# A change to a kernel

A Trainium2 kernel in raw Bass. Each change is traced through the code before it is run; then its result is given, and at the end why.

## The inputs

From the reference program:

~~~python
kernel_name = 'mk_macaron_d1_jaxref_r4_9a4957'
~~~

The reference program's inputs, by name, type and shape:

~~~text
L0_attn_x: float32 [4, 1024, 256]
L0_attn_ln_w: float32 [256]
L0_attn_ln_b: float32 [256]
L0_attn_W_in: float32 [256, 1120]
L0_attn_conv_w: float32 [4, 1, 544]
L0_attn_conv_b: float32 [544]
L0_attn_A_log: float32 [64]
L0_attn_Dp: float32 [64]
L0_attn_dt_bias: float32 [64]
L0_attn_rms_w: float32 [512]
L0_attn_W_out: float32 [512, 256]
L0_ffn_router_w: float32 [8, 256]
L0_ffn_w1: float32 [8, 256, 512]
L0_ffn_w2: float32 [8, 512, 256]
~~~

## The kernel

This version passes the check below. Parts that the changes do not touch are left out, as marked.

~~~python
import math
from contextlib import ExitStack
import concourse.bass as bass
from concourse import mybir
F32, F16, U8 = mybir.dt.float32, mybir.dt.float16, mybir.dt.uint8
U32, I32 = mybir.dt.uint32, mybir.dt.int32
ALU = mybir.AluOpType
ACT = mybir.ActivationFunctionType
AX = mybir.AxisListType
ds = bass.ds
P = 128
B, T, D = 4, 1024, 256
E, HID = 8, 512
QT = P // B
NT = B * T // P
# ... lines 16 to 25 left out
DI, DS_, DC, NH = 512, 16, 4, 64
HP = DI // NH
NB = DI // P
C_ID, C_HALF, C_QM, C_IOTA, C_ECAP, C_TAB, C_OCT, C_TOK, C_PAD, C_UNIT = range(10)
# ... lines 30 to 48 left out
    return r * len(PHASES[0]) + i
def settled(r):
    i = [groups for groups, _ in PHASES[r]].index(OLD[r]) + 1
    left = 2 * OLD[r] * GT_ + E - 1 - first_tile(r, i)
    for _, n in PHASES[r][i:-1]:
        left -= min(max(left - E, 0), n)
    return last_first(r) + left
XIN, YB, HB = 8, 3, 3
ROW = 2 * D + 6
SPARE = TILES - 2 * NT
NTAKE = 4
NIDX, NYL = 20, 8
NSTAGE = 8
# ... lines 62 to 68 stand in the diff
         (0.45970457792282104, -0.6549577116966248, 0.5710303783416748),
         (0.5534895062446594, -0.04552553594112396, 0.9979274272918701),
         (0.6860160827636719, 0.692435622215271, 0.5205329060554504))
C_W = [P, P, QT, E, E, NS, NS, 2 * (NT + 1), LT, E + 1]
C_OFF = [sum(C_W[:i]) for i in range(len(C_W) + 1)]
V_LNW, V_LNB, V_CW, V_CB, V_RMS, V_DTB, V_DP, V_AL = range(8)
V_W = [KD, KD, (NB + 1) * DC, NB + 1, NB, NH, NB, NH]
V_OFF = [sum(V_W[:i]) for i in range(len(V_W) + 1)]
def number(r, s):
    return r * TILES + s
def slot_of(r, s):
    return r * LT + s
TILE_AT = {slot_of(r, s): (r, s) for r in range(2) for s in range(TILES)}
# ... lines 82 to 92 left out
    def link(self, ins):
        self.n += 1
        ins.then_inc(self.sem, 1)
        self.eng.wait_ge(self.sem, self.n)
def build(nc, a, out):
    with ExitStack() as ctx:
        def sb(name, shape, dt=F32):
            return ctx.enter_context(nc.sbuf_tensor(name, shape, dt))
        def sem(name):
            return ctx.enter_context(nc.semaphore(name))
        banks = [ctx.enter_context(nc.psum_tensor(f"bank{i}", [P, 512], F32)) for i in range(6)]
        two_banks = ctx.enter_context(nc.psum_tensor("bank67", [P, 1024], F32))
        banks += [two_banks[:, 0:512], two_banks[:, 512:1024]]
        across = two_banks[:, 256:768]
# ... lines 107 to 113 left out
        def const(i, n=None):
            return cst[:, C_OFF[i]:C_OFF[i] + (n or C_W[i])]
        ident = const(C_ID)
# ... lines 117 to 122 left out
        turned_y = nc.dram_tensor("turned_y", (2 * P, DI), F32, kind="Internal").ap()
# ... lines 124 to 127 left out
        def carve(cols, dt=F32, rows=P, of=arena):
# ... lines 129 to 131 left out
            v = of[0:rows, at:at + n]
# ... lines 133 to 195 left out
        bd = carve(NH * B * HP)
        GT = carve(DI)
        xo = [carve(D), sb("xo", [P, D])]
        used[0] = experts_end
        diagD = carve(DI)
        upto = carve(QT * P, F16)
        used[0] = 0
        U = [carve((NB + 1) * B * (QT + DC - 1), of=lake) for p in range(2)]
        cv = [carve((NB + 1) * P, of=lake) for p in range(2)]
        th = carve((NB + 1) * P, of=lake)
        dtx = [carve(DI, of=lake) for p in range(2)]
        dtxw = carve(DI, of=lake)
        yi = [carve(DI, of=lake) for p in range(2)]
        y1 = carve(DI, of=lake)
        yc = carve(DI, of=lake)
        tz = carve(DI, of=lake)
        gz = [carve(DI, of=lake) for p in range(2)]
        G = carve(DI, of=lake)
        wz = sb("wz", [P, KD * DI])
        wx = sb("wx", [P, KD * DI])
        wbc = sb("wbc", [P, KD * P])
        wdt = sb("wdt", [P, KD * NH])
        wo = sb("wo", [P, NB * D])
        vec = sb("vec", [P, V_OFF[-1]])
# ... lines 220 to 227 stand in the diff
        bias = sb("bias", [1, 3 * NH], mybir.dt.bfloat16)
        rest_of_bias = sb("rest_of_bias", [1, NH])
        cmc = [sb(f"cmc{p}", [B * DS_, QT]) for p in range(2)]
        v_ = sb("v_", [P, NH])
        vabs = sb("vabs", [P, NH])
        e_ = sb("e_", [P, NH])
        sq = sb("sq", [P, len(LOG1P) * NH])
        centre = sb("centre", [P, len(LOG1P)])
        q_ = sb("q_", [P, NH])
        a_ = sb("a_", [P, NH])
        dt_ = [sb(f"dt{p}", [P, NH]) for p in range(2)]
        a16 = [sb(f"a16{p}", [P, 2 * NH], F16) for p in range(2)]
        ee = sb("ee", [P, 2 * NH + NH // 2])
        Hs = sb("Hs", [2 * B * DS_, DI // 2])
        hn = sb("hn", [2 * B * DS_, DI // 2])
# ... lines 243 to 245 left out
        def S(name):
            if name not in s:
                s[name] = sem(name)
            return s[name]
# ... lines 250 to 264 left out
        def sync_load(sp):
# ... lines 266 to 268 left out
            def groups_of_x(first, n):
                for g in range(first, first + n):
                    for b in range(B):
# ... lines 272 to 291 left out
        def split_high(act, k):
            n, hi, lo, raw = weight_part(k)
            act.wait_ge(S(f"stage_in{n % NSTAGE}"), 16 * (n // NSTAGE + 1))
            act.activation(hi, raw, ACT.Copy, scale=WSCALE).then_inc(S("high_done"), 1)
        def split_low(dve, k):
            n, hi, lo, raw = weight_part(k)
            dve.wait_ge(S("high_done"), k + 1)
            m = dve.scalar_tensor_tensor(out=lo, in0=raw, scalar=WSCALE, in1=hi, op0=ALU.mult, op1=ALU.subtract)
# ... lines 300 to 302 left out
        def route_dve(dve, r, chain):
            g0 = r * NG
            if r == 0:
# ... lines 306 to 308 left out
                dve.scalar_tensor_tensor(out=by_half[:, :, 1], in0=rw[:, :].rearrange("p (c e) -> p c e", e=E), scalar=WSCALE,
                                         in1=by_half[:, :, 0], op0=ALU.mult, op1=ALU.subtract).then_inc(S("rw_low"), 1)
            def start_count():
                dve.tensor_copy(counted[0][:, :], const(C_ECAP)).then_inc(S("counted"), 1)
            def stats(g):
                if r == 0:
                    dve.wait_ge(S(f"x_in{g}"), 16 * B)
# ... lines 316 to 325 left out
            def norm(g):
                dve.wait_ge(S("rstd"), g0 + g + 1)
                for h in range(2):
                    q = 2 * g0 + pair(g, h)
                    for x in range(2):
                        k = g * GT_ + 2 * h + x
                        m = dve.tensor_scalar(xh[q % 4][:, x * D:(x + 1) * D], Xk(k), row(mv, k, 2)[:, 0:1], row(rstd, k, 1),
                                              ALU.subtract, ALU.mult)
                    m.then_inc(S("xh"), 1)
            def low(g):
                d = drow[g % HG].rearrange("p (j c) -> p j c", c=ROW)
                for h in range(2):
                    q = 2 * g0 + pair(g, h)
                    dve.wait_ge(S("hi"), q + 1)
                    dve.tensor_tensor(d[:, 2 * h:2 * h + 2, D:2 * D], xh[q % 4].rearrange("p (j c) -> p j c", c=D),
                                      d[:, 2 * h:2 * h + 2, 0:D], ALU.subtract).then_inc(S("lo"), 1)
# ... lines 342 to 344 left out
            def choose(g):
# ... lines 346 to 352 left out
                dve.tensor_tensor(dm[g % 2][:, :], top[:, :, 1], top[:, :, 0], ALU.subtract).then_inc(S("dm"), 1)
# ... lines 354 to 357 left out
                chain.link(dve.tensor_tensor(oh[:, :].rearrange("p (c e) -> p c e", e=E),
                                          const(C_IOTA).unsqueeze(1).to_broadcast([P, 2 * GT_, E]),
# ... lines 360 to 363 left out
            def place_rows(g):
# ... lines 365 to 371 left out
                for x in range(2):
                    m = dve.tensor_tensor(pr4[:, :, x], oh4[:, :, x], rk4, ALU.mult)
# ... lines 374 to 380 left out
            def weights_of(g):
# ... lines 382 to 384 left out
                chain.link(dve.tensor_scalar(den[:, :], ed[p][:, :], 1.0, 2.0 * WSCALE, ALU.add, ALU.mult))
                chain.link(dve.reciprocal(wt[:, :, 0], den[:, :]))
                dve.tensor_tensor(wt[:, :, 1], wt[:, :, 0], ed[p][:, :], ALU.mult).then_inc(S("wts"), 1)
            def table(i):
# ... lines 389 to 393 left out
                chain.link(dve.tensor_tensor(cnt[:, 0:E], counted[groups % 2][:, :], const(C_ECAP), ALU.subtract))
# ... lines 395 to 402 left out
                if two:
# ... lines 404 to 406 left out
                    dve.tensor_tensor(avail[:, 0:E], mid[:, :], taken[:, 0:E], ALU.subtract)
                    dve.tensor_tensor(begin[:, E:2 * E], mid[:, :], const(C_UNIT)[:, 0:E], ALU.add)
                    dve.tensor_copy(begin[:, 2 * E:], const(C_UNIT)[:, E:])
                    dve.tensor_tensor(begin[:, 0:E], taken[:, 0:E], const(C_UNIT)[:, 0:E], ALU.add)
                    chain.link(dve.tensor_tensor(avail[:, E:], top, mid[:, :], ALU.subtract))
                else:
                    if groups == OLD[r]:
                        dve.tensor_copy(old[:, :], part)
                    dve.tensor_tensor(begin[:, 0:E + 1], taken[:, :], const(C_UNIT), ALU.add)
                    chain.link(dve.tensor_tensor(avail[:, 0:E], full, taken[:, 0:E], ALU.subtract))
                yield ("table", i, 0)
                tri = below[:, 0:j * j].rearrange("p (a b) -> p a b", b=j)
                index = const(C_TAB)[:, 0:j]
                dve.tensor_tensor(skip[:, 0:j], begin[:, 1:j + 1], begin[:, 0:j], ALU.subtract)
                chain.link(dve.tensor_tensor(tri, index.unsqueeze(2).to_broadcast([P, j, j]),
                                          index.unsqueeze(1).to_broadcast([P, j, j]), ALU.is_ge))
                chain.link(dve.tensor_tensor(tri, tri, avail[:, 0:j].unsqueeze(1).to_broadcast([P, j, j]), ALU.mult))
                dve.tensor_tensor(skip[:, 0:j], skip[:, 0:j], avail[:, 0:j], ALU.subtract)
                chain.link(dve.tensor_reduce(cum[:, 0:j], tri, AX.X, ALU.add))
                pv = past[:, 0:cols * j].rearrange("p (t e) -> p t e", e=j)
                tiles = const(C_TAB)[:, 0:cols]
                chain.link(dve.tensor_tensor(pv, tiles.unsqueeze(2).to_broadcast([P, cols, j]),
                                          cum[:, 0:j].unsqueeze(1).to_broadcast([P, cols, j]), ALU.is_ge))
                chain.link(dve.tensor_tensor(pv, pv, skip[:, 0:j].unsqueeze(1).to_broadcast([P, cols, j]), ALU.mult))
# ... lines 431 to 435 left out
                dve.scalar_tensor_tensor(out=tabi[:, at // 2:(at + cols) // 2], in0=couple[:, :, 1], scalar=float(UNITS),
                                         in1=couple[:, :, 0], op0=ALU.mult, op1=ALU.add)
# ... lines 438 to 441 left out
                chain.link(dve.tensor_tensor(octf[:, 0:cols], e[0:1, :], cst[0:1, C_OFF[C_OCT]:C_OFF[C_OCT] + cols], ALU.mult))
# ... lines 443 to 446 left out
                if not last:
                    chain.link(dve.tensor_scalar(cum[:, 0:j], cum[:, 0:j], float(n), None, ALU.min))
                    for lo in range(0, j, E):
                        chain.link(dve.tensor_tensor(taken[:, 0:E], taken[:, 0:E], cum[:, lo:lo + E], ALU.add))
                        f = 0 if lo else 1
                        chain.link(dve.tensor_tensor(taken[:, f:E], taken[:, f:E], cum[:, lo + f - 1:lo + E - 1], ALU.subtract))
# ... lines 453 to 455 left out
            stats(0)
            stats(1)
            yield ("stats", 1)
            if r:
                dve.wait_ge(S("m_intra"), NT)
            norm(0)
            low(0)
            for g in range(NG):
                ahead = g == 0 or (r == 0 and g == HG)
                if g + 2 < (NG if r else HG + 2):
                    stats(g + 2)
                    yield ("stats", g + 2)
                if g + 1 < NG and not (r == 0 and g == HG):
                    norm(g + 1)
                    yield ("norm", g + 1)
                choose(g)
                yield ("choose", g)
                if r == 0 and g == HG:
                    norm(g + 1)
# ... lines 475 to 490 left out
                if r == 0 and g == HG:
# ... lines 492 to 494 left out
                    for late in range(HG + 2, NG):
                        stats(late)
                    yield ("stats", NG - 1)
# ... lines 498 to 502 left out
        def route_act(act, r):
            g0 = r * NG
            if r == 0:
                act.wait_ge(S("const_in"), 48)
                by_half = rwf[:, :].rearrange("p (c two e) -> p c two e", two=2, e=E)
                act.activation(by_half[:, :, 0], rw[:, :].rearrange("p (c e) -> p c e", e=E), ACT.Copy, scale=WSCALE)\
                    .then_inc(S("rw_high"), 1)
            def turned_rows(g):
                for h in range(2):
# ... lines 512 to 515 left out
                    act.activation(xT[h][:, :], banks[h][:, :].bitcast(F16), ACT.Copy).then_inc(S("xt"), 1)
            def rows(g):
# ... lines 518 to 520 left out
                for h in range(2):
                    q = 2 * g0 + pair(g, h)
                    act.wait_ge(S("xh"), q + 1)
                    act.activation(d[:, 2 * h:2 * h + 2, 0:D], xh[q % 4].rearrange("p (j c) -> p j c", c=D), ACT.Copy)\
                        .then_inc(S("hi"), 1)
                tk = const(C_TOK).rearrange("p (k two) -> p k two", two=2)[:, g * GT_:(g + 1) * GT_]
                act.activation(drow32[g % HG].rearrange("p (j c) -> p j c", c=ROW // 2)[:, :, D:D + 2], tk, ACT.Copy)\
# ... lines 528 to 531 left out
            rows(0)
            turned_rows(0)
            for g in range(NG):
                if g + 1 < NG:
                    rows(g + 1)
                    yield ("rows", g + 1)
# ... lines 538 to 608 left out
        def route_pool(pool, r):
# ... lines 610 to 624 left out
            if r == 0:
# ... lines 626 to 629 left out
                pool.tensor_copy(tail(zrow)[:, 0:2], const(C_TOK)[:, 2 * NT:]).then_inc(S("zrow_set"), 1)
# ... lines 631 to 751 left out
        PE_TURNS = {60: ("turned_norm", 0), 63: ("projected", 0), 69: ("sums", 0), 73: ("turned_norm", 1), 76: ("projected", 1)}
# ... lines 753 to 807 left out
                if s >= 3:
                    down(s - 3)
                if s - 1 in PE_AT[r]:
                    until(routing, PE_AT[r][s - 1])
                if s - 1 in PE_TURNS and r == 0:
                    until(turns, PE_TURNS[s - 1])
        def up_ps(n):
            return banks[6 + n % 2]
        def down_ps(n):
            return banks[4 + n % 2][:, 0:D]
        ACT_AT = ({1: ("rows", 6), 2: ("ratio", 5), 4: ("turned", 6), 8: ("rows", 7), 9: ("ratio", 6), 11: ("turned", 7),
                   14: ("ratio", 7)},
                  {1: ("rows", 5), 2: ("ratio", 4), 4: ("turned", 5), 9: ("rows", 6), 10: ("ratio", 5), 11: ("turned", 6),
                   14: ("rows", 7), 15: ("ratio", 6), 16: ("turned", 7), 19: ("ratio", 7)})
        PADS_AT = (20, 25)
        ACT_TURNS = {44: ("setup",), 50: ("choices", 0), 52: ("choices", 1), 59: ("shifted", 0), 61: ("normed", 0), 64: ("factors", 0),
                     65: ("channels", 0), 70: ("sums", 0), 73: ("shifted", 1), 75: ("normed", 1), 77: ("tanh", 0)}
        def experts_act(act, r, routing, turns=()):
            until(routing, ("turned", 4) if r else ("turned", 5))
            def relu(s):
                n = number(r, s)
                if n == 0:
                    act.wait_ge(S("stage_used"), 4 * NCHUNK)
                act.wait_ge(S("up"), n + 1)
                if n >= 2:
                    act.wait_ge(S("hq"), n - 1)
                act.activation(hr[n % 2][:, :], up_ps(n)[:, :], ACT.Relu, scale=1.0 / WSCALE).then_inc(S("hr"), 1)
                act.wait_ge(S("hr"), n + 1)
                if n >= HB:
                    act.wait_ge(S("down"), n - HB + 1)
                act.activation(hh[n % HB][:, :], hr[n % 2][:, :], ACT.Square).then_inc(S("hh"), 1)
            def yout(s):
                n = number(r, s)
# ... lines 841 to 843 left out
                act.activation(ysb[n % YB][:, :], down_ps(n), ACT.Copy).then_inc(S("ysb"), 1)
# ... lines 845 to 847 left out
                if s >= 2:
                    yout(s - 2)
                if s in ACT_AT[r]:
                    until(routing, ACT_AT[r][s])
                if s in ACT_TURNS and r == 0:
                    until(turns, ACT_TURNS[s])
                if PADS_AT[r] <= s < PADS_AT[r] + E // 2:
                    pads(act, r, [2 * (s - PADS_AT[r]) + 1])
                if r and s >= STORE_AT and (s - STORE_AT) % GT_ == 0:
                    store_rows(act, (s - STORE_AT) // GT_)
        DVE_AT = ({0: ("stats", NG - 1), 1: ("choose", 5), 2: ("low", 6), 4: ("place", 5), 5: ("table", 1, 0), 6: ("table", 1, 2),
                   7: ("norm", 7), 8: ("choose", 6), 9: ("low", 7), 11: ("place", 6), 13: ("choose", 7), 16: ("place", 7),
                   17: ("table", 2, 0), 18: ("table", 2, 1), 19: ("table", 2, 2), 20: None},
                  {0: ("norm", 5), 1: ("choose", 4), 2: ("low", 5), 4: ("place", 4), 5: ("table", 1, 0), 6: ("table", 1, 2),
                   8: ("choose", 5), 9: ("low", 6), 11: ("place", 5), 13: ("choose", 6), 14: ("low", 7), 16: ("place", 6),
                   18: ("choose", 7), 21: ("place", 7), 22: ("table", 2, 0), 23: ("table", 2, 1), 24: ("table", 2, 2), 25: None})
        DVE_TURNS = {42: ("setup",), 55: ("stats", 0), 59: ("norm", 0), 66: ("steps", 0), 67: ("stats", 1), 71: ("norm", 1),
                     72: ("conv", 0, 0), 73: ("conv", 0, 1), 74: ("conv", 0, 2)}
        def experts_dve(dve, r, routing, chain, turns=()):
            def take(s0):
                w = min(NTAKE, TILES - s0)
                if pool_tail(r, s0):
                    dve.wait_ge(S(f"tail_in{slot_of(r, s0) // NTAKE % 2}"), tails_in(r, s0))
                for s in range(s0, s0 + w):
                    if not pool_tail(r, s):
                        dve.wait_ge(S(f"xin_{slot_of(r, s) % XIN}"), rows_in(r, s))
                    was = before(NIDX, r, s)
                    if was:
                        n = number(*was)
                        dve.wait_ge(S(f"yst_{n % YB}"), 16 * (n // YB + 1))
                m = slot_of(r, s0)
                x = tails.rearrange("p (s c) -> p s c", c=3)[:, m % XIN:m % XIN + w]
                pl = place[m // NTAKE % 2]
# ... lines 881 to 883 left out
                chain.link(dve.tensor_tensor(pad, x[:, :, 1], const(C_PAD)[:, s0:s0 + w], ALU.mult))
                dve.tensor_tensor(didx[:, m % NIDX:m % NIDX + w], at, pad, ALU.add).then_inc(S("didx"), 1)
            def low(n):
# ... lines 887 to 889 left out
                dve.tensor_tensor(hq[n % 2][:, :], hr[n % 2][:, :], hr[n % 2][:, :], ALU.mult).then_inc(S("hq"), 1)
# ... lines 891 to 894 left out
                dve.tensor_tensor(hl[n % HB][:, :], hq[n % 2][:, :], hh[n % HB][:, :], ALU.subtract).then_inc(S("hl"), 1)
            until(routing, ("place", 3) if r else ("split",))
            for s in range(TILES):
# ... lines 898 to 902 left out
                if s in DVE_TURNS and r == 0:
                    until(turns, DVE_TURNS[s])
# ... lines 905 to 919 left out
        def combine(dve, k):
            y = yl[k % NYL]
            dve.wait_ge(S(f"yl_{k % NYL}"), 16 * (k // NYL + 1))
            dve.scalar_tensor_tensor(out=Xk(k), in0=y[:, 0:D], scalar=row(wts, 2 * k, 1), in1=Xk(k),
                                     op0=ALU.mult, op1=ALU.add).then_inc(S("xhalf"), 1)
            dve.wait_ge(S("xhalf"), k + 1)
            dve.scalar_tensor_tensor(out=Xk(k), in0=y[:, D:2 * D], scalar=row(wts, 2 * k + 1, 1), in1=Xk(k),
                                     op0=ALU.mult, op1=ALU.add).then_inc(S("yl_used"), 1)
# ... lines 928 to 930 left out
        def store_rows(act, g):
            n = NT // 8
            act.wait_ge(S("yl_used"), n * (g + 1))
            for b in range(B):
# ... lines 935 to 937 left out
        def store_out(act):
            for g in range(len(range(STORE_AT, TILES + 2, GT_)), 8):
                store_rows(act, g)
            act.wait_ge(S("stored"), 16 * B * 8)
# ... lines 942 to 947 left out
        def taps(p, lo, n):
            return U[p][:, :].rearrange("p (j b t) -> p j b t", b=B, t=QT + DC - 1)[:, :, :, lo:lo + n]
# ... lines 950 to 955 left out
        def after(eng, name, count):
            if count > 0:
                eng.wait_ge(S(name), count)
        def inside(k):
            return 0 <= k < NT
        NTAP = (DC - 1) * (NB + 1)
# ... lines 962 to 965 left out
        cb_ps, bt_ps = banks[2][:, P:P + QT], banks[2][:, P + QT:P + QT + B * DS_]
        def by_heads(g):
            return R[:, :].rearrange("p (h t) -> p h t", t=QT)[:, :, g * TG:(g + 1) * TG]
        def mamba_dve(dve, routing, chain):
            dve.wait_ge(S("m_in"), 16 * 6)
            dve.memset(Hs[:, :], 0.0).then_inc(S("m_alog"), 1)
# ... lines 972 to 975 left out
            for n in range(3):
# ... lines 977 to 980 left out
                dve.tensor_tensor(rest_of_bias[:, :], rest_of_bias[:, :], part, ALU.subtract).then_inc(S("m_one"), 1)
            dve.tensor_scalar(negA[:, :], vc(V_AL), A_LOG_MAX, None, ALU.min).then_inc(S("m_alog"), 1)
            for j in range(NB):
                dve.tensor_scalar(wo[:, j * D:(j + 1) * D], wo[:, j * D:(j + 1) * D], vc(V_RMS, j, 1), None, ALU.mult)\
                    .then_inc(S("m_wo"), 1)
            for j in range(NB):
                dve.tensor_scalar(diagD[:, j * P:(j + 1) * P], ident, vc(V_DP, j, 1), 0.5, ALU.mult, ALU.mult)\
                    .then_inc(S("m_wo"), 1)
            yield ("setup",)
            dve.wait_ge(S("m_expA"), 1)
            dve.tensor_scalar(negA[:, :], negA[:, :], -1.0, None, ALU.mult).then_inc(S("m_negA"), 1)
            dve.wait_ge(S("m_negA"), 1)
            def stats(k):
# ... lines 994 to 998 left out
                dve.tensor_scalar(ma[:, 9:10], ma[:, 7:8], 1.0 + EPS, EPS * EPS, ALU.mult, ALU.add).then_inc(S("m_va"), 1)
            def norm(k):
                dve.wait_ge(S("m_ra"), k + 1)
                after(dve, "m_xm", k)
                dve.tensor_scalar(xn[:, :], Xk(k), ma[:, 6:7], ma[:, 11:12], ALU.subtract, ALU.mult).then_inc(S("m_xn"), 1)
                dve.tensor_scalar(ma[:, 12:13], ma[:, 10:11], 1.0, None, ALU.add).then_inc(S("m_shift"), 1)
                dve.scalar_tensor_tensor(out=ma[:, 13:14], in0=ma[:, 6:7], scalar=-1.0, in1=ma[:, 10:11],
                                         op0=ALU.mult, op1=ALU.mult).then_inc(S("m_shift"), 1)
            def steps(k):
                p = k % 2
                for n, (_, _, c) in enumerate(LOG1P):
                    dve.wait_ge(S("m_e"), len(LOG1P) * k + n + 1)
# ... lines 1011 to 1023 stand in the diff
                dve.wait_ge(S("m_Ub"), k + 1)
                for c in range(DC - 1):
                    for j in range(NB + 1):
                        o = cv[p][:, j * P:(j + 1) * P].rearrange("p (b t) -> p b t", t=QT)
                        if c:
                            dve.wait_ge(S("m_tap"), k * NTAP + ((c - 1) * (NB + 1) + j + 1))
                        dve.scalar_tensor_tensor(out=o, in0=taps(p, c, QT)[:, j], scalar=vc(V_CW, j * DC + c, 1), in1=o,
                                                 op0=ALU.mult, op1=ALU.add).then_inc(S("m_tap"), 1)
                    yield ("conv", k, c)
            def silu(k):
                p = k % 2
                dve.wait_ge(S("m_th"), k + 1)
# ... lines 1036 to 1049 stand in the diff
                dve.tensor_tensor(cb[k % 2][:, :], cb_ps, const(C_QM), ALU.mult).then_inc(S("m_cb"), 1)
            def stepped(k):
                p = k % 2
                dve.wait_ge(S("m_xsp"), k + 1)
                dve.tensor_tensor(by_head(dtx[p][:, :]), by_head(banks[4][:, :]), heads(dt_[p][:, :], HP), ALU.mult)\
                    .then_inc(S("m_dtx"), 1)
            def gate_in(k):
                dve.wait_ge(S("m_tz"), k + 1)
                dve.scalar_tensor_tensor(out=gz[k % 2][:, :], in0=tz[:, :], scalar=1.0, in1=banks[3][:, :],
                                         op0=ALU.add, op1=ALU.mult).then_inc(S("m_gz"), 1)
            def carried(k):
                after(dve, "m_car", 16 * k)
                dve.wait_ge(S("m_inter"), k + 1)
                dve.wait_ge(S("m_ee"), k + 1)
                dve.tensor_tensor(by_head(yc[:, :]), by_head(across), heads(ee[:, 0:NH], HP), ALU.mult)\
                    .then_inc(S("m_yi"), 1)
            def weighted(k):
                dve.wait_ge(S("m_ee"), k + 1)
                dve.wait_ge(S("m_dtx"), k + 1)
                dve.tensor_tensor(by_head(dtxw[:, :]), by_head(dtx[k % 2][:, :]), heads(ee[:, NH:2 * NH], HP), ALU.mult)\
                    .then_inc(S("m_dtxw"), 1)
            def faded(k):
# ... lines 1072 to 1074 left out
                by_half = Hs[:, :].rearrange("p (h e) -> p h e", e=HP)
                dve.tensor_tensor(by_half, by_half, ee[:, 2 * NH:].unsqueeze(2).to_broadcast([P, NH // 2, HP]), ALU.mult)\
                    .then_inc(S("m_Hd"), 1)
            def decays(k, g):
# ... lines 1079 to 1081 left out
                dve.tensor_tensor(u, u, cb[k % 2][:, g * TG:(g + 1) * TG].unsqueeze(1).to_broadcast([P, NH, TG]), ALU.mult)\
                    .then_inc(S("m_M"), 1)
            def gate(k):
# ... lines 1085 to 1087 left out
                dve.tensor_tensor(G[:, :], yi[p][:, :], gz[p][:, :], ALU.mult).then_inc(S("m_G"), 1)
            for i in range(FIRST, LAST):
# ... lines 1090 to 1093 left out
                if inside(i + 2):
                    stats(i + 2)
                    yield ("stats", i + 2)
# ... lines 1097 to 1102 left out
                if inside(i + 2):
                    norm(i + 2)
                    yield ("norm", i + 2)
# ... lines 1106 to 1109 left out
                    yield from conv(i + 1)
                if i == NT - 1:
                    until(routing, ("stats", 1))
                if inside(i):
                    gate_in(i)
                if inside(i + 1):
                    silu(i + 1)
                    masked(i + 1)
                    own_batch(i + 1)
                    yield ("masked", i + 1)
                if inside(i + 2):
                    steps(i + 2)
                    yield ("steps", i + 2)
                if inside(i + 1):
                    pairs(i + 1)
                    stepped(i + 1)
                if i == NT - 1:
                    until(routing, ("place", 0))
        def mamba_pool(pool, routing):
            pool.wait_ge(S("m_in"), 16 * 6)
            pool.memset(taps(1, QT, DC - 1), 0.0).then_inc(S("m_zeroed"), 1)
            def deviation(k):
                pool.wait_ge(S("m_va"), k + 1)
                hold(pool, "pool")
                pool.tensor_tensor(ma[:, 10:12], ma[:, 8:10], mhalf[:, 0:2], ALU.pow).then_inc(S("m_ra"), 1)
            def rms(k):
                pool.wait_ge(S("m_ss"), k + 1)
                hold(pool, "pool")
                pool.tensor_scalar(mss[:, 1:2], mss[:, 0:1], 1.0 / DI, 4.0 * EPS, ALU.mult, ALU.add)\
                    .then_inc(S("m_ms"), 1)
                pool.wait_ge(S("m_ms"), k + 1)
                after(pool, "m_x", k)
# ... lines 1142 to 1151 left out
            def add_state(k):
                pool.wait_ge(S("m_hn"), k + 1)
                pool.wait_ge(S("m_Hd"), k + 1)
                pool.dma_start(Hs[:, :], hn[:, :], accum_op=ALU.add).then_inc(S("m_state"), 16)
# ... lines 1156 to 1191 left out
        def mamba_sync(sp):
# ... lines 1193 to 1195 left out
            def spread(k):
# ... lines 1197 to 1200 left out
                for b in range(B):
                    sp.dma_start(bd[b * QT:(b + 1) * QT, b * DI:(b + 1) * DI], dtx[k % 2][b * QT:(b + 1) * QT, :])\
                        .then_inc(S("m_bd"), 16)
            def move(k):
# ... lines 1205 to 1208 left out
                for j in range(4):
                    sp.dma_start(whole.rearrange("(b t) (j c) -> j t b c", b=B, j=4)[j],
                                 y1[j * QT:(j + 1) * QT, :].rearrange("t (b c) -> t b c", b=B)).then_inc(S("m_yw"), 16)
# ... lines 1212 to 1226 left out
        def mamba_act(act, routing):
            act.wait_ge(S("m_in"), 16 * 6)
            act.wait_ge(S("m_alog"), 2)
            act.activation(negA[:, :], negA[:, :], ACT.Exp).then_inc(S("m_expA"), 1)
# ... lines 1231 to 1233 left out
            yield ("setup",)
# ... lines 1235 to 1240 left out
            def sums(k):
                act.wait_ge(S("m_ep"), k + 1)
                after(act, "m_Hd", k)
                act.activation(ee[:, :], sums_ps, ACT.Exp, scale=1.0 / ASCALE).then_inc(S("m_ee"), 1)
            def decays(k, g):
                act.wait_ge(S("m_Lp"), 4 * k + g + 1)
                if g == 0:
                    after(act, "m_intra", k)
                act.activation(by_heads(g), banks[5 - g % 2][:, :].rearrange("p (t h) -> p h t", h=NH), ACT.Exp, scale=1.0 / ASCALE)\
# ... lines 1250 to 1253 left out
            def turned_gate(k):
                act.wait_ge(S("m_GTp"), k + 1)
                after(act, "m_o", k)
                act.activation(GT[:, :], banks[1][:, :], ACT.Copy).then_inc(S("m_GT"), 1)
# ... lines 1258 to 1262 left out
            def shifted(k):
                act.wait_ge(S("m_shift"), 2 * (k + 1))
                act.activation(Xk(k), Xk(k), ACT.Identity, scale=ma[:, 12:13], bias=ma[:, 13:14]).then_inc(S("m_xm"), 1)
            def normed(k):
                act.wait_ge(S("m_xT"), k + 1)
                after(act, "m_z", k - 1)
                for c in range(KD):
                    m = act.activation(xnT[k % 2][:, c * P:(c + 1) * P], banks[0][:, c * P:(c + 1) * P], ACT.Identity,
                                       scale=vc(V_LNW, c, 1), bias=vc(V_LNB, c, 1))
                m.then_inc(S("m_xnT"), 1)
            def out_of_heads(k):
                after(act, "m_yw", 64 * k)
                act.wait_ge(S("m_intra"), k + 1)
                act.activation(y1[:, :].rearrange("t (b r e) -> t r b e", b=B, e=HP),
                               banks[6][:, :].rearrange("t (r b e) -> t r b e", b=B, e=HP), ACT.Copy).then_inc(S("m_y1"), 1)
            def tanh_conv(k):
# ... lines 1279 to 1285 stand in the diff
                after(act, "m_a", 2 * k)
                act.activation(vabs[:, :], v_ps, ACT.Abs).then_inc(S("m_abs"), 1)
                act.activation(v_[:, :], v_ps, ACT.Copy).then_inc(S("m_v"), 1)
                act.wait_ge(S("m_abs"), 2 * k + 1)
                act.activation(e_[:, :], vabs[:, :], ACT.Exp, scale=-1.0).then_inc(S("m_abs"), 1)
            def factors(k):
                act.wait_ge(S("m_abs"), 2 * k + 2)
                for n, (c, _, _) in enumerate(LOG1P):
                    act.activation(sq[:, n * NH:(n + 1) * NH], e_[:, :], ACT.Square, scale=c, bias=centre[:, n:n + 1])\
                        .then_inc(S("m_e"), 1)
            def last_taps(k):
                p = k % 2
                act.wait_ge(S("m_U"), k) if k else act.wait_ge(S("m_zeroed"), 1)
                after(act, "m_Ub", k)
                after(act, "m_tap", (k - 1) * NTAP)
                act.activation(taps(p, 0, DC - 1), taps(1 - p, QT, DC - 1), ACT.Copy)
# ... lines 1302 to 1308 stand in the diff
                               ACT.Copy).then_inc(S("m_Ub"), 1)
# ... lines 1310 to 1316 stand in the diff
                                   scale=vc(V_CW, j * DC + DC - 1, 1), bias=vc(V_CB, j, 1))
# ... lines 1318 to 1327 stand in the diff
                after(act, "m_xout", 16 * (k - 1))
                act.activation(xo[k % 2][:, :], banks[5][:, 0:D], ACT.Identity, scale=mss[:, 2:3]).then_inc(S("m_x"), 1)
            def skipped(k):
                act.wait_ge(S("m_xdp"), k + 1)
                after(act, "m_G", k - 1)
                act.activation(yi[k % 2][:, :], banks[3][:, :], ACT.Copy).then_inc(S("m_yd"), 1)
            def state(k):
                act.wait_ge(S("m_sp"), k + 1)
                after(act, "m_state", 16 * k)
                act.activation(hn[:, :], banks[7][:, 0:DI // 2], ACT.Copy).then_inc(S("m_hn"), 1)
            def turned_b(k):
                act.wait_ge(S("m_cbp"), k + 1)
                act.wait_ge(S("m_cb"), k + 1)
                act.activation(bt[k % 2][:, :], bt_ps, ACT.Copy).then_inc(S("m_bt"), 1)
            for i in range(FIRST, LAST):
# ... lines 1343 to 1356 left out
                if inside(i + 1):
                    sums(i + 1)
                    yield ("sums", i + 1)
                if inside(i):
                    gate_in(i)
                if inside(i + 2):
                    shifted(i + 2)
                    yield ("shifted", i + 2)
                    normed(i + 2)
                    last_taps(i + 2)
                    yield ("normed", i + 2)
                if inside(i - 1):
                    finish(i - 1)
                if inside(i):
                    out_of_heads(i)
                if inside(i + 1):
                    tanh_conv(i + 1)
                    yield ("tanh", i + 1)
                if inside(i + 2):
                    steps(i + 2)
                    channels_bc(i + 2)
                    factors(i + 2)
                    yield ("factors", i + 2)
                if inside(i + 1):
                    spread_c(i + 1)
                    yield ("spread_c", i + 1)
                if inside(i + 2):
                    channels(i + 2)
                    yield ("channels", i + 2)
                if inside(i + 1):
                    turned_b(i + 1)
                if i == NT - 1:
                    until(routing, ("ratio", 0))
        def mamba_pe(pe, routing):
            pe.wait_ge(S("m_in"), 16 * 6)
            pe.wait_ge(S("m_one"), 6)
            pe.wait_ge(S("m_wo"), 2 * NB)
            def proj(o, w, n, lo, xp, tokens_first, last=True):
                for c in range(KD):
                    x = xnT[xp][:, c * P:(c + 1) * P]
                    ww = w[:, c * n + lo:c * n + lo + (n if tokens_first else P)]
                    m = pe.matmul(o, x if tokens_first else ww, ww if tokens_first else x, start=c == 0,
                                  stop=last and c == KD - 1)
                return m
            def sums(k):
                p = k % 2
                pe.wait_ge(S("m_a"), 2 * (k + 1))
                after(pe, "m_ee", k)
                pe.wait_ge(S("m_v"), k + 1)
                pe.wait_ge(S("m_xnT"), k + 1)
                for r in range(2):
                    rows = slice(r * B * DS_, (r + 1) * B * DS_)
                    for n in range(2):
                        part = a16[p][:, n * NH + r * NH // 2:n * NH + (r + 1) * NH // 2]
                        pe.matmul(sums_ps[rows, 2 * NH:], chunk16[:, rows], part, start=n == 0, stop=n == 1)
                for i, mask in enumerate((upto16, past16)):
                    for n in range(2):
                        m = pe.matmul(sums_ps[:, i * NH:(i + 1) * NH], mask, a16[p][:, n * NH:(n + 1) * NH], start=n == 0, stop=n == 1)
                m.then_inc(S("m_ep"), 1)
            def inter(k):
                pe.wait_ge(S("m_state"), 16 * k) if k else pe.wait_ge(S("m_alog"), 2)
                pe.wait_ge(S("m_cm"), k + 1)
# ... lines 1419 to 1425 stand in the diff
                if g == 0:
                    after(pe, "m_x", k - 1)
                elif g == 1:
                    pe.wait_ge(S("m_dtx"), k + 1)
                else:
                    pe.wait_ge(S("m_L"), 4 * k + g - 1)
                for t in range(g * TG, (g + 1) * TG):
                    o = banks[5 - g % 2][:, (t - g * TG) * NH:(t - g * TG + 1) * NH]
                    for n in range(2):
                        m = pe.matmul(o, upto[:, t * P:(t + 1) * P], a16[p][:, n * NH:(n + 1) * NH], start=n == 0, stop=n == 1)
                m.then_inc(S("m_Lp"), 1)
            def state(k):
                pe.wait_ge(S("m_yi"), k + 1)
                pe.wait_ge(S("m_dtxw"), k + 1)
                pe.wait_ge(S("m_bt"), k + 1)
                for r in range(2):
                    m = pe.matmul(banks[7][r * B * DS_:(r + 1) * B * DS_, 0:DI // 2], bt[k % 2][:, :],
                                  dtxw[:, r * DI // 2:(r + 1) * DI // 2], start=True, stop=True)
                m.then_inc(S("m_sp"), 1)
            def gate_in(k):
                pe.wait_ge(S("m_yd"), k + 1)
                proj(banks[3][:, :], wz, DI, 0, k % 2, True).then_inc(S("m_z"), 1)
            def turned_gate(k):
# ... lines 1449 to 1451 left out
                for j in range(NB):
                    m = pe.transpose(banks[1][:, j * P:(j + 1) * P], G[:, j * P:(j + 1) * P], ident)
                m.then_inc(S("m_GTp"), 1)
            def project_out(k):
# ... lines 1456 to 1458 left out
                for j in range(NB):
                    m = pe.matmul(banks[5][:, 0:D], GT[:, j * P:(j + 1) * P], wo[:, j * D:(j + 1) * D],
                                  start=j == 0, stop=j == NB - 1)
                m.then_inc(S("m_o"), 1)
            def turned_norm(k):
                pe.wait_ge(S("m_xn"), k + 1)
                after(pe, "m_ee", k)
                for c in range(KD):
                    m = pe.transpose(banks[0][:, c * P:(c + 1) * P], xn[:, c * P:(c + 1) * P], ident)
# ... lines 1468 to 1481 left out
            def project_in(k):
# ... lines 1483 to 1485 left out
                for j in range(NB):
                    m = proj(banks[1][:, j * P:(j + 1) * P], wx, DI, j * P, k % 2, False)
                m.then_inc(S("m_up"), 1)
            def intra(k):
                pe.wait_ge(S("m_bd"), 16 * B * (k + 1))
# ... lines 1491 to 1494 left out
                by_b = bd[:, :].rearrange("p (b h e) -> p h b e", b=B, e=HP)
                for r in range(NH // 4):
                    for j in range(4):
                        h = j * (NH // 4) + r
                        m = pe.matmul(banks[6][j * QT:(j + 1) * QT, r * B * HP:(r + 1) * B * HP], by_t[:, h], by_b[:, h],
                                      start=True, stop=True)
                m.then_inc(S("m_intra"), 1)
            def turned_channels(k):
                pe.wait_ge(S("m_si"), k + 1)
                if k == 0:
                    pe.wait_ge(S("ysb"), TILES)
                after(pe, "m_L", 4 * k)
                for j in range(NB):
                    m = pe.transpose(banks[4][:, j * P:(j + 1) * P], th[:, j * P:(j + 1) * P], ident)
# ... lines 1509 to 1522 stand in the diff
                    m = pe.matmul(banks[3][:, j * P:(j + 1) * P], th[:, j * P:(j + 1) * P], diagD[:, j * P:(j + 1) * P],
                                  start=True, stop=True)
                m.then_inc(S("m_xdp"), 1)
            pe.wait_ge(S("m_upto"), 16)
            for i in range(FIRST, LAST):
                if inside(i):
                    inter(i)
                    decays(i, 0)
                    decays(i, 1)
                    state(i)
                    decays(i, 2)
                    decays(i, 3)
# ... lines 1535 to 1537 left out
                if inside(i + 1):
                    sums(i + 1)
                    yield ("sums", i + 1)
# ... lines 1541 to 1602 left out
def constants():
# ... lines 1604 to 1607 left out
    parts = {
        C_ID: p == q,
        C_HALF: np.where(p < B * DS_, 0.25, 0.5) * (p % (B * DS_) // DS_ == q // QT),
# ... lines 1611 to 1621 left out
    c16 = np.concatenate([p == q, p < q, np.ones((P, P), bool), same & (p <= q), same & (p > q),
                          p // QT == q % (B * DS_) // DS_], axis=1).astype(np.float16)
# ... lines 1624 to 1627 left out
def kernel(**inputs):
# ... lines 1629 to 1634 left out
    channels = np.concatenate([np.arange(DI), DI + np.arange(2 * DS_).reshape(2, 1, DS_).repeat(B, 1).ravel()])
    cw = g["attn_conv_w"][:, 0, channels].reshape(DC, NB + 1, P).transpose(2, 1, 0).reshape(P, -1)
    cbias = g["attn_conv_b"][channels].reshape(NB + 1, P).T
    rows = [np.broadcast_to(g[n], (P, NH)) for n in ("attn_dt_bias", "attn_A_log")]
    vectors = np.concatenate([g["attn_ln_w"].reshape(KD, P).T, g["attn_ln_b"].reshape(KD, P).T, cw, cbias,
                              g["attn_rms_w"].reshape(NB, P).T, rows[0],
                              g["attn_Dp"].repeat(HP).reshape(NB, P).T, rows[1]], axis=1)
    arrays = {
        "x": g["attn_x"], "router": g["ffn_router_w"].T, "w1": g["ffn_w1"], "w2": g["ffn_w2"],
        "wz": W[:, 0:DI], "wx": W[:, DI:2 * DI],
        "wbc": W[:, 2 * DI:][:, np.arange(2 * DS_).reshape(2, 1, DS_).repeat(B, 1).ravel()],
# ... lines 1646 to 1652 left out
    out = nc.dram_tensor("out", (B, T, D), F32, kind="ExternalOutput").ap()
# ... lines 1654 to 1656 left out
~~~

## The check

Each version is built for the chip and then run in the instruction-level simulator with its race detector on. The run must end, and the outputs must be finite and agree with the reference within bounds. A version can fail by a data race, a semaphore race, a deadlock, NaN or inf, wrong values, a read of memory that it has not written, or a refusal by the build. The simulator fills memory that was never written with NaN and refuses most reads of bytes that still belong to an earlier tile.

## Change 1, to the kernel above

~~~diff
--- before.py
+++ after.py
@@ -62,7 +62,6 @@
 XTH_FREE = 2 * (NSTAGE + 3)
 ARENA, LAKE = 8984, 8952
 CLAMP = -110.0
-DOWN = 2.0 ** -20
 ASCALE = 128.0
 A_LOG_MAX = 88.0
 LOG1P = ((0.4144192636013031, -0.962152361869812, 0.0742628201842308),
@@ -220,8 +219,8 @@
         negA = sb("negA", [P, NH])
         xn = sb("xn", [P, D])
         xnT = [sb(f"xnT{p}", [P, D]) for p in range(2)]
-        bm = sb("bm", [B * DS_, P])
-        cm = [sb(f"cm{p}", [2 * B * DS_, P]) for p in range(2)]
+        bc = [sb(f"bc{p}", [P, P]) for p in range(2)]
+        cm = [sb(f"cm{p}", [B * DS_, P]) for p in range(2)]
         bt = [sb(f"bt{p}", [P, B * DS_]) for p in range(2)]
         cb = [sb(f"cb{p}", [P, QT]) for p in range(2)]
         one = sb("one", [1, P], mybir.dt.bfloat16)
@@ -1011,13 +1010,13 @@
                     chain.link(dve.scalar_tensor_tensor(out=q_[:, :], in0=sq[:, n * NH:(n + 1) * NH], scalar=c,
                                                       in1=q_[:, :] if n else e_[:, :], op0=ALU.add, op1=ALU.mult))
                 chain.link(dve.scalar_tensor_tensor(out=dt_[p][:, :], in0=v_[:, :], scalar=0.0, in1=q_[:, :], op0=ALU.max, op1=ALU.add))
-                chain.link(dve.scalar_tensor_tensor(out=a_[:, :], in0=dt_[p][:, :], scalar=DOWN, in1=negA[:, :],
+                chain.link(dve.scalar_tensor_tensor(out=a_[:, :], in0=dt_[p][:, :], scalar=ASCALE, in1=negA[:, :],
                                                   op0=ALU.mult, op1=ALU.mult))
-                chain.link(dve.tensor_scalar(a_[:, :], a_[:, :], CLAMP * DOWN, ASCALE / DOWN, ALU.max, ALU.mult))
                 high, rest = a16[p][:, 0:NH], a16[p][:, NH:2 * NH]
-                dve.tensor_copy(high, a_[:, :]).then_inc(S("m_a"), 1)
+                dve.tensor_scalar(high, a_[:, :], CLAMP * ASCALE, None, ALU.max).then_inc(S("m_a"), 1)
                 dve.wait_ge(S("m_a"), 2 * k + 1)
-                dve.tensor_tensor(rest, a_[:, :], high, ALU.subtract).then_inc(S("m_a"), 1)
+                dve.scalar_tensor_tensor(out=rest, in0=a_[:, :], scalar=CLAMP * ASCALE, in1=high, op0=ALU.max, op1=ALU.subtract)\
+                    .then_inc(S("m_a"), 1)
             def conv(k):
                 p = k % 2
                 dve.wait_ge(S("m_U"), k + 1)
@@ -1036,14 +1035,11 @@
                 dve.scalar_tensor_tensor(out=th[:, :], in0=th[:, :], scalar=1.0, in1=cv[p][:, :],
                                          op0=ALU.add, op1=ALU.mult).then_inc(S("m_si"), 1)
             def masked(k):
-                n = B * DS_
                 dve.wait_ge(S("m_si"), k + 1)
-                dve.tensor_tensor(bm[:, :], th[0:n, NB * P:], const(C_HALF)[0:n, :], ALU.mult).then_inc(S("m_g"), 1)
-                dve.tensor_tensor(cm[k % 2][0:n, :], th[n:2 * n, NB * P:], const(C_HALF)[n:2 * n, :], ALU.mult)\
-                    .then_inc(S("m_g"), 1)
+                dve.tensor_tensor(bc[k % 2][:, :], th[:, NB * P:], const(C_HALF), ALU.mult).then_inc(S("m_g"), 1)
             def own_batch(k):
-                dve.wait_ge(S("m_g"), 2 * (k + 1))
-                dve.tensor_reduce(cmc[k % 2][:, :], cm[k % 2][0:B * DS_, :].rearrange("p (b t) -> p t b", b=B),
+                dve.wait_ge(S("m_g"), k + 1)
+                dve.tensor_reduce(cmc[k % 2][:, :], bc[k % 2][B * DS_:, :].rearrange("p (b t) -> p t b", b=B),
                                   mybir.AxisListType.X, ALU.add).then_inc(S("m_cmc"), 1)
             def pairs(k):
                 dve.wait_ge(S("m_cbp"), k + 1)
@@ -1279,7 +1275,7 @@
                 act.wait_ge(S("m_tap"), (k + 1) * NTAP)
                 after(act, "m_xsp", k)
                 after(act, "m_xdp", k)
-                after(act, "m_g", 2 * k)
+                after(act, "m_g", k)
                 act.activation(th[:, :], cv[k % 2][:, :], ACT.Tanh, scale=0.5).then_inc(S("m_th"), 1)
             def steps(k):
                 act.wait_ge(S("m_dtp"), k + 1)
@@ -1302,7 +1298,7 @@
             def channels_bc(k):
                 p = k % 2
                 act.wait_ge(S("m_bcp"), k + 1)
-                after(act, "m_g", 2 * (k - 1))
+                after(act, "m_g", k - 1)
                 act.activation(cv[p][:, NB * P:], banks[2][:, 0:P], ACT.Identity, scale=vc(V_CW, NB * DC + DC - 1, 1),
                                bias=vc(V_CB, NB, 1))
                 act.activation(taps(p, DC - 1, QT)[:, NB], banks[2][:, 0:P].rearrange("p (b t) -> p b t", t=QT),
@@ -1310,7 +1306,7 @@
             def channels(k):
                 p = k % 2
                 act.wait_ge(S("m_up"), k + 1)
-                after(act, "m_g", 2 * (k - 1))
+                after(act, "m_g", k - 1)
                 after(act, "m_tap", (k - 1) * NTAP)
                 for j in range(NB):
                     act.activation(cv[p][:, j * P:(j + 1) * P], banks[1][:, j * P:(j + 1) * P], ACT.Identity,
@@ -1318,10 +1314,9 @@
                 act.activation(taps(p, DC - 1, QT)[:, 0:NB], banks[1][:, :].rearrange("p (j b t) -> p j b t", b=B, t=QT),
                                ACT.Copy).then_inc(S("m_U"), 1)
             def spread_c(k):
-                act.wait_ge(S("m_g"), 2 * (k + 1))
+                act.wait_ge(S("m_g"), k + 1)
                 after(act, "m_inter", k - 1)
-                n = B * DS_
-                act.activation(cm[k % 2][n:2 * n, :], cm[k % 2][0:n, :], ACT.Copy).then_inc(S("m_cm"), 1)
+                act.activation(cm[k % 2][:, :], bc[k % 2][B * DS_:, :], ACT.Copy).then_inc(S("m_cm"), 1)
             def finish(k):
                 act.wait_ge(S("m_o"), k + 1)
                 act.wait_ge(S("m_rr"), k + 1)
@@ -1419,7 +1414,7 @@
                 after(pe, "m_y1", k)
                 for r in range(2):
                     rows = slice(r * B * DS_, (r + 1) * B * DS_)
-                    m = pe.matmul(across[:, r * DI // 2:(r + 1) * DI // 2], cm[k % 2][rows, :], Hs[rows, :], start=True, stop=True)
+                    m = pe.matmul(across[:, r * DI // 2:(r + 1) * DI // 2], (bc if r else cm)[k % 2][rows, :], Hs[rows, :], start=True, stop=True)
                 m.then_inc(S("m_inter"), 1)
             def decays(k, g):
                 p = k % 2
@@ -1509,14 +1504,14 @@
                 m.then_inc(S("m_xsp"), 1)
             def pairs(k):
                 n = B * DS_
-                pe.wait_ge(S("m_g"), 2 * (k + 1))
+                pe.wait_ge(S("m_g"), k + 1)
                 after(pe, "m_cb", k)
                 after(pe, "m_bt", k)
                 if inside(k + 1):
                     pe.wait_ge(S("m_Ub"), k + 2)
                 pe.wait_ge(S("m_cmc"), k + 1)
-                pe.matmul(cb_ps, bm[:, :], cmc[k % 2][:, :], start=True, stop=True)
-                pe.transpose(bt_ps, bm[:, :], ident[0:n, 0:n]).then_inc(S("m_cbp"), 1)
+                pe.matmul(cb_ps, bc[k % 2][0:n, :], cmc[k % 2][:, :], start=True, stop=True)
+                pe.transpose(bt_ps, bc[k % 2][0:n, :], ident[0:n, 0:n]).then_inc(S("m_cbp"), 1)
             def skipped(k):
                 after(pe, "m_gz", k)
                 for j in range(NB):
~~~

### Trace

1. The diff, in order.
 - Constants: `DOWN` is deleted.
 - Buffers: `bm` [64,128] goes; `bc[p]` [128,128] twice comes in; `cm[p]` shrinks from 128 rows to 64.
 - DVE `steps`: `a_` takes the factor `ASCALE`; the separate clamp is gone; `high` and `rest` each apply `max`; semaphore `m_a`.
 - DVE `masked`: one multiply into `bc` with one `m_g` increment. `own_batch` waits `k + 1` and reads `bc` rows 64 to 127.
 - ACT: `tanh_conv`, `channels_bc` and `channels` halve their `m_g` counts. `spread_c` copies `bc[64:]` into `cm`.
 - PE: `inter` takes `cm` for r = 0 and `bc` for r = 1. `pairs` reads `bc[0:64]` and waits `m_g` at `k + 1`.

2. Does anything printed still name `DOWN` or `bm`? The printed uses of `DOWN` are the two replaced lines, and those of `bm` are in `masked` and `pairs`, all replaced. Net allocation is two 512-byte rows added and one removed, 512 bytes per partition; the total cannot be formed from the printed lines.

3. Arithmetic of `steps`. Before: dt * 2^-20 * negA, clamped at -110 * 2^-20, then times 128 * 2^20. Now: dt * 128 * negA, with max against -14080. Both scale by powers of two, so ordinary values agree bit for bit. Could the larger scale overflow? `negA` is at most exp(88), about 1.65e38 in magnitude, so dt * 128 * negA may reach -inf for an extreme `A_log`. `a_` is read only through `ALU.max` with -14080 on the printed lines, so -inf becomes -14080 in `high`, and `rest` is -14080 minus -14080 = 0. dt = 0 gives 0 times a finite number. No NaN arises, and -14080 fits fp16.

4. Order inside `steps`. The write of `a_` is a `chain.link`, so DVE waits for it before `high`. `high` increments `m_a` to 2k+1, DVE waits for that, then `rest` reads `a_` and `high` and makes 2k+2. PE `sums` waits `2 * (k + 1)`: 2 at k=0, 4 at k=1. Is a wait lost with the removed link? It only waited on the chain's own semaphore for the deleted instruction, and `link` counts by itself. The next write of `a_` is in `steps(k+1)`, behind several DVE links, and `rest(k)` read `a_` before too. The form `tensor_scalar(..., None, ALU.max)` has the shape of the `ALU.min` line in `table`; an fp32 `in0` with an fp16 `in1` stands in `split_low` as well.

5. Values of `bc`. `C_HALF` is 0.25 for p < 64 and 0.5 above, times the batch mask, for all 128 rows. One multiply of `th[:, NB * P:]` by it gives the old `bm` in rows 0 to 63 and the old `cm[0:64]` contents in rows 64 to 127. Shapes: [128,128] three times. Both SBUF inputs start at partition 0, so the different-quadrant hazard of the Trainium skill's "VectorE: DVE Perf Modes" does not arise.

6. Moved partitions. `own_batch` reads 64 rows from partition 64 and writes `cmc` at partition 0; the old `masked` already read at 64 and wrote at 0, and the reduction stays on the free axis. `rearrange("p (b t) -> p t b")` gives [64,32,4], reduced to [64,32] = `cmc`. `spread_c` takes [64,128] from partition 64 to 0. In `inter`, r = 0 pairs `cm[0:64]` with `Hs[0:64]`, r = 1 pairs `bc[64:128]` with `Hs[64:128]`: both operands share their start. In `pairs`, `bc[0:64]`, `cmc` and `ident[0:64, 0:64]` all start at 0. Every slice is in bounds.

7. Counts of `m_g`. `masked(k)` now makes k+1. k=0: `own_batch`, `spread_c` and PE `pairs` wait for 1. k=15: they wait for 16. k=31, with NT=32: they wait for 32, the final value. `tanh_conv(k)` waits for k, so `masked(k-1)` has read `th` before it is overwritten; at k=0 `after` skips it. `channels_bc(k)` and `channels(k)` wait k-1, meaning `masked(k-2)` finished, after its `m_si` wait on `silu(k-2)` reading `cv[p]`. All printed waits are halved, and only DVE increments. No printed wait exceeds what is produced.

8. First reads. Does each new reader see its writer finished? `own_batch` waits `m_g`; `spread_c` waits `m_g`; `pairs` waits `m_g` and `m_cmc`. `inter(k)` waits `m_cm` at k+1, which ACT raises only after its own `m_g` wait, so both `cm` and `bc` are covered. Trip i has `masked(i+1)` and `inter(i)`, so k=0 is made in the trip before.

9. Overwriting `bc[k % 2]`. `masked(k)` must follow the readers of k-2: `own_batch`, `spread_c`, `pairs`, and now `inter(k-2)` with r = 1, a longer life than `bm` had. Take k=2, in DVE trip 1. `silu(2)` waits `m_th` at 3. ACT issues `tanh_conv(2)` in trip 1 after `out_of_heads(1)`, which waits `m_intra` at 2. PE's second `intra` lies in a left-out place, but `inter(0)` opens trip 0. On DVE, `carried(k)` waits `m_inter` at k+1 and its call is left out too. Either path puts `inter(0)` before `masked(2)`: `m_inter` sits on the last matmul, and "TensorE: Matmul & The Clock Gate" of the Trainium skill states that MATMULs complete in program order.

10. The remaining readers of k-2. `inter(k-2)` waited `m_cm` at k-1, so `spread_c(k-2)` is done as well. DVE `pairs(k-2)` waited `m_cbp` at k-1, which covers the matmul and the transpose. PE `pairs(k-2)` waited `m_cmc`, which covers `own_batch(k-2)`. For k=31 the same argument runs with `m_inter` at 30.

11. Overwriting `cm[k % 2]`. Only `spread_c(k)` writes it, after `m_inter` at k-1, meaning `inter(k-2)` ended. DVE no longer touches it. Is a cycle formed? `masked` gains no wait, and ACT and PE wait at equivalent points, so no edge is new.

12. Weighing. No printed fault is found. The riskiest new access is PE's r = 1 read of `bc` in `inter` against `masked` two steps later; the `m_intra` wait in `out_of_heads` ahead of `tanh_conv` closes it, with `m_th` carrying it to DVE. What remains is the space total and the left-out calls. The forecast is a pass.

Verdict before the run: it passes the check (chance of passing: 89 in 100).

### Result

The version produced NaN or inf.

~~~text
NonfiniteError: a_ has 5358 nonfinite elements, 65.4052734375%
~~~

## Trying a fix

The message reports 5358 nonfinite elements in `a_`, 65.4052734375% of its 128 x 64 = 8192. The line that writes `a_` now forms dt * ASCALE * negA. `negA` reaches -exp(88), about -1.65e38, so with the factor 128 any dt above roughly 0.016 passes the fp32 limit and stores -inf. Step 3 computed this overflow but accepted it because `high` and `rest` apply `max` afterwards; the stored intermediate is itself checked. The changed scalar set it off. A repair must keep the stored product finite, and it can bound it before scaling up. Restoring `DOWN` and the clamp instruction supplies both with the earlier arithmetic. Lowering `A_LOG_MAX` would instead alter decays at very small dt. The printed lines show no second such product.

~~~diff
--- before.py
+++ after.py
@@ -63,4 +63,5 @@
 ARENA, LAKE = 8984, 8952
 CLAMP = -110.0
+DOWN = 2.0 ** -20
 ASCALE = 128.0
 A_LOG_MAX = 88.0
@@ -1011,6 +1012,7 @@
                                                       in1=q_[:, :] if n else e_[:, :], op0=ALU.add, op1=ALU.mult))
                 chain.link(dve.scalar_tensor_tensor(out=dt_[p][:, :], in0=v_[:, :], scalar=0.0, in1=q_[:, :], op0=ALU.max, op1=ALU.add))
-                chain.link(dve.scalar_tensor_tensor(out=a_[:, :], in0=dt_[p][:, :], scalar=ASCALE, in1=negA[:, :],
+                chain.link(dve.scalar_tensor_tensor(out=a_[:, :], in0=dt_[p][:, :], scalar=DOWN, in1=negA[:, :],
                                                   op0=ALU.mult, op1=ALU.mult))
+                chain.link(dve.tensor_scalar(a_[:, :], a_[:, :], CLAMP * DOWN, ASCALE / DOWN, ALU.max, ALU.mult))
                 high, rest = a16[p][:, 0:NH], a16[p][:, NH:2 * NH]
                 dve.tensor_scalar(high, a_[:, :], CLAMP * ASCALE, None, ALU.max).then_inc(S("m_a"), 1)
~~~

The product is scaled by 2^-20 before `negA` enters, so it stays finite, and the clamp bounds `a_` at -14080 after scaling. The `max` in `high` and `rest` then changes nothing, so both equal the earlier values. `chain.link` orders and counts the added instruction, and `m_a` is untouched. The remaining risk is a second fault, hidden by the first: the reuse of `bc` against `inter`, or the space total. Neither shows a printed defect, so a pass is likely. Chance of passing: 88 in 100.

The patched version passed the check.

The pass confirms that restoring `DOWN` and the early clamp removes the nonfinite `a_`; the patched version was not run on a chip. It cures the overflow where `a_` is formed. It gives up the change's shorter `steps`: one instruction and its chain wait return, while `ALU.max` in `high` and `rest` is now redundant. Those two lines could return to the copy and subtraction. The message prints no values, but the two versions differ only in the scale factor and the early clamp, so the nonfinite elements are products that overflowed.

## Why change 1 failed

The deciding rule comes from the check: NaN or inf fails a version, and the message shows that an intermediate buffer counts. Before the change, the down-scaled product kept the stored value finite until the clamp bounded it. On a chip, `ALU.max` with -14080 turns -inf into -14080 in both printed reads, so by the code only the checker objects (not run).

The trace in hindsight. Step 3 went wrong in closing the overflow with "`a_` is read only through `ALU.max`". That shows that the later values stay finite; it does not show that the check ignores `a_`. The check lists "NaN or inf" as a failure besides requiring finite outputs. Step 3 also asked only for NaN at its end.

The removed text pointed the same way. `DOWN = 2.0 ** -20` kept the product finite until the clamp, beside `A_LOG_MAX = 88.0`, whose exponential is already within a factor of about 2.06 of the fp32 maximum. Step 3 spoke of "an extreme `A_log`" without asking how many elements it would reach.

Step 12 then left the overflow out of its weighing, stating "No printed fault is found". The patched version keeps the new `bc` buffers and their counts, and it passed, in line with the order arguments of steps 7 to 11.

To carry over. When a change removes a down-scaling or moves a clamp behind a stored product, bound the product at the largest admitted operand and ask whether the stored buffer itself stays finite. A later `max` that repairs the value does not satisfy a check that also inspects intermediates.
